# A change to a kernel

A Trainium2 kernel in Tile. Each change is traced through the code before it is run; then its result is given, and at the end why.

## The inputs

From the reference program:

~~~python
kernel_name = 'mk_gnn_resnorm_d1_gnn_r8_b32963'
def setup_inputs(seed: int=0):
    np.random.seed(seed)
    _w = jnp.asarray
    def _rec_inputs():
        import jax
        import jax.numpy as jnp
        _gk = jax.random.key(seed)
        x = -0.000202 + 1 * jax.random.normal(jax.random.fold_in(_gk, 1), (6250, 128), jnp.float32)
        src = jax.random.randint(jax.random.fold_in(_gk, 2), (100000,), 0, 6250, jnp.int32)
        dst = jax.random.randint(jax.random.fold_in(_gk, 3), (100000,), 0, 6250, jnp.int32)
        _o = jnp.argsort(dst, stable=True)
        src = src[_o]
        dst = dst[_o]
        edge_attr_4 = 0.000714719 + 1.00021 * jax.random.normal(jax.random.fold_in(_gk, 11), (100000, 4), jnp.float32)
        return (x, src, dst, edge_attr_4)
    x, src, dst, edge_attr_4 = _rec_inputs()
    def _L0_gnn_setup():
        import jax, jax.numpy as jnp
        import numpy as np
        N = 6250
        E = 100000
        H = 128
        ED = 4
        def layer_norm(x, g, b, eps=1e-05):
            mu = jnp.mean(x, axis=-1, keepdims=True)
            var = jnp.mean(jnp.square(x - mu), axis=-1, keepdims=True)
            return (x - mu) * jax.lax.rsqrt(var + eps) * g + b
        key = jax.random.key(seed)
        ks = jax.random.split(key, 12)
        def lin(k, fan_in, fan_out):
            bound = 1.0 / np.sqrt(fan_in)
            kw, kb = jax.random.split(k)
            W = jax.random.uniform(kw, (fan_in, fan_out), minval=-bound, maxval=bound, dtype=jnp.float32)
            b = jax.random.uniform(kb, (fan_out,), minval=-bound, maxval=bound, dtype=jnp.float32)
            return (W, b)
        node_features = jax.random.normal(ks[0], (N, H), dtype=jnp.float32)
        edge_index = jax.random.randint(ks[1], (2, E), 0, N, dtype=jnp.int32)
        edge_features = jax.random.normal(ks[2], (E, ED), dtype=jnp.float32)
        mW1, mb1 = lin(ks[3], 2 * H + ED, H)
        mW2, mb2 = lin(ks[4], H, H)
        uW1, ub1 = lin(ks[5], 2 * H, H)
        uW2, ub2 = lin(ks[6], H, H)
        ln_g = jnp.ones((H,), dtype=jnp.float32)
        ln_b = jnp.zeros((H,), dtype=jnp.float32)
        return {'node_features': node_features, 'edge_features': edge_features, 'mW1': mW1, 'mb1': mb1, 'mW2': mW2, 'mb2': mb2, 'uW1': uW1, 'ub1': ub1, 'uW2': uW2, 'ub2': ub2, 'ln_g': ln_g, 'ln_b': ln_b, 'edge_index': edge_index}
    _L0_gnn_all = _L0_gnn_setup()
    _L0_gnn_in = {k: v for k, v in _L0_gnn_all.items() if k in ('mW1', 'mb1', 'mW2', 'mb2', 'uW1', 'ub1', 'uW2', 'ub2', 'ln_g', 'ln_b')}
    del _L0_gnn_all
    return {'x': x, 'src': src, 'dst': dst, 'edge_attr_4': edge_attr_4, 'L0_gnn_mW1': _L0_gnn_in['mW1'], 'L0_gnn_mb1': _L0_gnn_in['mb1'], 'L0_gnn_mW2': _L0_gnn_in['mW2'], 'L0_gnn_mb2': _L0_gnn_in['mb2'], 'L0_gnn_uW1': _L0_gnn_in['uW1'], 'L0_gnn_ub1': _L0_gnn_in['ub1'], 'L0_gnn_uW2': _L0_gnn_in['uW2'], 'L0_gnn_ub2': _L0_gnn_in['ub2'], 'L0_gnn_ln_g': _L0_gnn_in['ln_g'], 'L0_gnn_ln_b': _L0_gnn_in['ln_b']}
~~~

## The kernel

This version passes the check below. Parts that the changes do not touch are left out, as marked.

~~~python
# ... lines 1 to 4 stand in the diff
from concourse.masks import make_identity
# ... lines 6 to 12 stand in the diff
ENG = mybir.EngineType
PSUM = bass.MemoryType.PSUM
DRAM = bass.MemoryType.DRAM
P = 128
EPS = 1e-5
IN_RANGE = "indices of nodes, which the reference takes to be in range"
@with_exitstack
def kernel_body(
    ctx: ExitStack,
    tc: tile.TileContext,
    x: bass.AP,
    src: bass.AP,
    dst: bass.AP,
    edge_attr: bass.AP,
    mW1: bass.AP,
    mb1: bass.AP,
    mW2: bass.AP,
# ... lines 30 to 37 left out
):
    nc = tc.nc
    N, H = x.shape
    E, ED = edge_attr.shape
    assert H == P and mW1.shape[0] == 2 * H + ED
    NT = -(-N // P)
    NP = NT * P
    G = 8
    GE = G * P
    NG = -(-E // GE)
    assert NG <= P
    W = 80
    NW = NP + W
    AW = 768
    K1 = W + ED
    RB = 14
    AHEAD = 4
    LEAD = 3
    RAW = 5
    NM = 4
    NST = 3
    NC = 10
    EC = E // NC
    EQ = 80
    EJ = EC // EQ
    TI = -(-E // P)
    SQ = 112
    SK = NG * G // SQ
    assert NG % RB == 0 and EC * NC == E and EJ * EQ == EC and SQ * SK == NG * G
    BN = 4
    batches = [(BN * k, BN) for k in range(NT // BN - 1)]
    rest_t = NT - BN * len(batches)
    batches += [(NT - rest_t, rest_t - 2), (NT - 2, 2)]
# ... lines 71 to 76 stand in the diff
        return [(i, min(g, n - i)) for i in range(0, n, g)]
    def tiles_of(g):
        return min(G, TI - g * G)
    def batch_of(g):
        return next(k for k in range(NB) if g <= last[k])
    def bcast(name, row):
        t = consts.tile([P, H], F32, name=name)
        nc.sync.dma_start(t, row.rearrange("(o f) -> o f", o=1).to_broadcast([P, H]))
# ... lines 85 to 90 stand in the diff
    ps = edges.enter_context(tc.tile_pool(name="edge_ps", bufs=2, space=PSUM))
    ps1 = edges.enter_context(tc.tile_pool(name="one_ps", bufs=1, space=PSUM))
    start = ExitStack()
    first = start.enter_context(tc.tile_pool(name="first", bufs=1, side="right"))
# ... lines 95 to 103 stand in the diff
    nf = N // P
    w1 = consts.tile([P, 2, H], F32, name="w1")
    xs, xT = {}, {}
    def load_x(eng, k, pool, **kw):
        i0, n = batches[k]
        xs[k] = pool.tile([P, BN, H], F32, **kw)
        if i0 + n > nf:
            nc.vector.memset(xs[k][:, nf - i0, :], 0.0)
            eng.dma_start(xs[k][: N - nf * P, nf - i0, :], x[nf * P :])
        n = min(n, nf - i0)
        eng.dma_start(
            xs[k][:, :n, :], x[i0 * P : (i0 + n) * P].rearrange("(i p) c -> p i c", p=P)
        )
    def load_first(k):
        eng = nc.sync if k % 2 else nc.scalar
        if k < 2:
            load_x(eng, k, node, name="x", bufs=3)
        else:
            load_x(eng, k, first, name=f"x{k}")
    load_first(0)
    load_first(1)
    nc.scalar.dma_start(w1, mW1[: 2 * H].rearrange("(s k) f -> k s f", k=P))
    for k in range(2, NB):
        load_first(k)
    ident = consts.tile([P, P], F32, name="ident")
# ... lines 129 to 136 stand in the diff
        n = k1 - k0
        src_n = first.tile([SQ, SK, P], F32, name="src_n")
        nc.vector.tensor_copy(src_n[:, :n], src_l[:, k0:k1])
        pt = wide()
        for k in range(n):
            nc.tensor.transpose(pt[:, k, :SQ], src_n[:, k, :], ident[:SQ, :SQ])
        nc.vector.tensor_copy(
            src_s[:, k0 * SQ : k1 * SQ].rearrange("c (k q) -> c k q", q=SQ), pt[:, :n, :SQ]
        )
# ... lines 146 to 151 stand in the diff
        if g >= NG:
            return
        rows[g] = gath.tile([P, G, H], F32, name="ga")
        for i in range(tiles_of(g)):
            nc.gpsimd.indirect_dma_start(
                out=rows[g][:, i, :],
                out_offset=None,
                in_=x if g < RAW else tab_a[:, :],
                in_offset=bass.IndirectOffsetOnAxis(ap=src_i[:, g, i : i + 1], axis=0),
            )
    for g in range(RAW - 1):
        fetch(g)
    floor_i = first.tile([1, NG], I32, name="floor_i")
    ceil_i = first.tile([1, (NB + 1) * G], I32, name="ceil_i")
    nc.gpsimd.iota(
        floor_i[:, 1:-1], pattern=[[BN * P, NG // G], [0, G]], base=0, channel_multiplier=0
    )
# ... lines 169 to 192 stand in the diff
    low = full // 32 * 32
    if rest:
        nc.vector.memset(dst_l[low:NG], N)
    nc.sync.dma_start(dst_l[:low], dst[: low * GE].rearrange("(p j) -> p j", j=GE))
    for k in range(low, full):
        nc.sync.dma_start(
            dst_l[k : k + 1], dst[k * GE : (k + 1) * GE].rearrange("(o j) -> o j", o=1)
        )
    if rest:
        nc.sync.dma_start(
# ... lines 203 to 217 stand in the diff
    nc.vector.memset(eps, EPS)
    zero = consts.tile([P, 1], F32, name="zero")
    nc.vector.memset(zero, 0.0)
    deg_g = consts.tile([W, NG], F32, name="deg_g")
    rel = consts.tile([P, NG, G], F32, name="rel")
    base_p = consts.tile([P, NG], F32, name="base_p")
# ... lines 224 to 229 stand in the diff
        return pt[0:1, :n]
    def destination_lists():
        base_c = first.tile([NG, 1], F32, name="base_c")
        nc.vector.tensor_copy(base_c, dst_l[:, 0:1])
        rel_n = first.tile([P, GE], F32, name="rel_n")[:NG]
        nc.vector.tensor_scalar(rel_n, dst_l, base_c, None, op0=OP.subtract)
        pt = wide()
        for i in range(G):
            nc.tensor.transpose(pt[:, i, :NG], rel_n[:, i * P : (i + 1) * P], ident[:NG, :NG])
        nc.vector.tensor_copy(rel.rearrange("c g i -> c i g"), pt[:, :, :NG])
        base_f = first.tile([1, NG], F32, name="base_f")
        row = to_row(base_c, NG)
        nc.vector.tensor_copy(base_f, row)
        p_b = narrow()
        nc.tensor.matmul(p_b[:, :NG], ones[0:1, :], base_f, start=True, stop=True)
        nc.vector.tensor_scalar(base_p, p_b[:, :NG], p_col, None, op0=OP.add)
        nc.vector.memset(floor_i[:, 0:1], 0)
        nc.vector.memset(floor_i[:, last[NB - 2] + 1 :], batches[NB - 1][0] * P)
        off = first.tile([1, NG], F32, name="off")
# ... lines 249 to 261 stand in the diff
        mid = (W - 1) / 2
# ... lines 263 to 269 stand in the diff
        nc.vector.tensor_scalar(worst[:, 1:2], worst[:, 1:2], -1.0, None, op0=OP.mult)
        nc.vector.tensor_reduce(worst[:, 2:3], off, AX.X, OP.max)
        nc.vector.tensor_scalar(worst[:, 2:3], worst[:, 2:3], float(W - AW), None, op0=OP.add)
        nc.vector.tensor_sub(lim, base_f, lim)
        nc.vector.tensor_reduce(worst[:, 3:4], lim, AX.X, OP.max)
        nc.vector.tensor_reduce(worst[:, 0:1], worst, AX.X, OP.max)
        nc.vector.tensor_scalar(bad_i, worst[:, 0:1], 0.0, None, op0=OP.is_gt)
    turn = edges.enter_context(tc.tile_pool(name="turn", bufs=1))
    ea_l = {}
    def attributes(c):
        t = turn.tile([EQ, EJ * ED], F32, name="ea_l")
        chunk = edge_attr[c * EC : (c + 1) * EC]
        nc.sync.dma_start(t, chunk.rearrange("(q j) d -> q (j d)", q=EQ))
        ea_l[c] = t
    def attribute_rows(c):
        t = turn.tile([EQ, ED, EJ], F32, name="ea_t")
        nc.scalar.copy(t, ea_l.pop(c).rearrange("q (j d) -> q d j", d=ED))
        to = ea_d[:, c * EC : (c + 1) * EC]
# ... lines 288 to 297 left out
    def by_node(t):
        return t[:NP].rearrange("(i p) f -> p i f", p=P)
    def turned_x(k, pt, pool, **kw):
        n = batches[k][1]
        for i in range(n):
            nc.tensor.transpose(pt[:, i, :], xs[k][:, i, :], ident)
        xT[k] = pool.tile([P, BN * P], F32, **kw)
        nc.scalar.copy(xT[k][:, : n * P], pt[:, :n, :].rearrange("p i f -> p (i f)"))
    def product(k, part, pm):
        n = batches[k][1]
        for i in range(n):
            nc.tensor.matmul(
                pm[:, i, :], xT[k][:, i * P : (i + 1) * P], w1[:, part, :], start=True, stop=True
            )
    def make_b(k):
        i0, n = batches[k]
        pm = bank()
        product(k, 1, pm)
        tb = node.tile([P, BN, H], F32, name="o")
        nc.vector.tensor_add(tb[:, :n], pm[:, :n], b1[:, None, :].to_broadcast([P, n, H]))
        nc.sync.dma_start(by_node(tab_b)[:, i0 : i0 + n, :], tb[:, :n])
# ... lines 319 to 327 stand in the diff
            turned_x(k, pt, node, name="xT", bufs=3)
        else:
            turned_x(k, pt, first, name="xT", bufs=2)
        return pt
    pt = {0: turned_first(0)}
    for k in range(NB):
        if k + 1 < NB:
            pt[k + 1] = turned_first(k + 1)
        make_a(k, pt.pop(k)[:, BN:])
        if k == 4:
# ... lines 338 to 343 stand in the diff
    zeros = first.tile([W, H], F32, name="zeros")
    nc.vector.memset(zeros, 0.0)
    nc.sync.dma_start(tab_b[NP:NW], zeros)
    pad = first.tile([ED, NG * GE - E], F32, name="pad")
    nc.vector.memset(pad, 0.0)
    nc.sync.dma_start(ea_d[:, E:], pad)
    w2 = consts.tile([P, H], F32, name="w2")
    u1 = consts.tile([P, 2, H], F32, name="u1")
    u2 = consts.tile([P, H], F32, name="u2")
    mb2_row = consts.tile([1, H], F32, name="mb2_row")
    mb2_col = consts.tile([P, 1], F32, name="mb2_col")
    ub1_col = consts.tile([P, 1], F32, name="ub1_col")
    wc = consts.tile([P, H], F32, name="wc")
    bc_row = consts.tile([1, H], F32, name="bc_row")
    ub2_row = consts.tile([1, BN, H], F32, name="ub2_row")
# ... lines 359 to 371 left out
    def merged():
        pt = narrow()
        nc.tensor.transpose(pt[:, :H], w2, ident)
        w2t = first.tile([P, H], F32, name="w2t")
        nc.scalar.copy(w2t, pt[:, :H])
        pw = narrow()
        nc.tensor.matmul(pw[:, :H], w2t, u1[:, 1, :], start=True, stop=True)
        nc.scalar.copy(wc, pw[:, :H])
        pb = narrow()
        nc.tensor.matmul(pb[0:1, :H], mb2_col, u1[:, 1, :], start=True, stop=True)
        nc.scalar.copy(bc_row, pb[0:1, :H])
    hbuf, stbuf = [], []
    for k in range(2):
        hbuf.append(consts.tile([P, G, H], F32, name=f"h{k}"))
# ... lines 386 to 391 stand in the diff
                of[0:1, g : g + RB],
                engines=(eng,),
                min_val=0,
                max_val=top,
                skip_runtime_bounds_check_because=IN_RANGE,
            )
            for k, v in enumerate(vals):
                to[g + k] = v
    def load(g):
# ... lines 401 to 411 stand in the diff
        n = tiles_of(g)
        nc.vector.tensor_scalar(
            stbuf[g % NST][:W],
            near.pop(g),
            base_p[:W, g : g + 1],
            0.0,
            op0=OP.is_equal,
            op1=OP.add,
            accum_out=deg_g[:, g : g + 1],
        )
        oh[g] = work.tile([P, G, W], F32, name="oh", bufs=3)
        nc.vector.tensor_tensor(
            oh[g][:, :n],
            w_row[:, None, :].to_broadcast([P, n, W]),
            rel[:, g, :n, None].to_broadcast([P, n, W]),
            op=OP.is_equal,
        )
    def turned_rows(g):
        ga = rows.pop(g)
        px = wide()
        for i in range(G):
            nc.tensor.transpose(px[:, i, :], ga[:, i, :], ident)
        xg[g] = first.tile([P, G, P], F32, name="xg", bufs=2)
        nc.vector.tensor_copy(xg[g], px)
    def before_rows(g):
        if g >= NG:
            return
        raw = g < RAW
        pre[g] = wide()
        st = stbuf[g % NST].rearrange("k (i c) -> k i c", i=G)
        for i in range(tiles_of(g)):
            nc.tensor.matmul(pre[g][:, i, :], st[:, i, :], mv[g % NM], start=True, stop=not raw)
            if raw:
                nc.tensor.matmul(
                    pre[g][:, i, :], xg[g][:, i, :], w1[:, 0, :], start=False, stop=True
                )
        xg.pop(g, None)
    def hidden(g):
        n = tiles_of(g)
        h = hbuf[g % 2]
        p = pre.pop(g)
        if g < RAW:
            nc.scalar.activation(h, p, AF.Silu)
            return
        s = rows.pop(g)
        nc.vector.tensor_add(s[:, :n], s[:, :n], p[:, :n])
# ... lines 458 to 464 stand in the diff
            nc.tensor.matmul(pt[:, :W], h[:, i, :], o[:, i, :], start=i == 0, stop=i == n - 1)
        return pt
    acc, deg = {}, {}
    def open_batch(k):
        acc[k] = node.tile([P, AW], F32, name="acc")
        deg[k] = node.tile([1, AW], F32, name="deg")
        c0 = 0
        if k:
            width = batches[k - 1][1] * P
            c0 = AW - width
            nc.scalar.copy(acc[k][:, :c0], acc[k - 1][:, width:])
            nc.scalar.copy(deg[k][:, :c0], deg[k - 1][:, width:])
        nc.scalar.copy(acc[k][:, c0:], zero.to_broadcast([P, AW - c0]))
        nc.scalar.copy(deg[k][:, c0:], zero[0:1].to_broadcast([1, AW - c0]))
    def add(g, pt):
        k = batch_of(g)
        for to, of in ((acc[k], pt[:, :W]), (deg[k], pt[0:1, P : P + W])):
            to = to[:, bass.ds(offs[g], W)]
            nc.vector.tensor_add(to, to, of)
        if g == last[k] and k + 1 < NB:
            open_batch(k + 1)
# ... lines 486 to 488 left out
    def moments(to, v, n):
        for i in range(n):
            st = node.tile([P, 6], F32, name="bn")
# ... lines 492 to 509 left out
        py = bank()
# ... lines 511 to 516 left out
    def inverse(*parts):
        r = node.tile([P, 2, 2 * BN], F32, name="r")
        lo, hi = parts[0][0], parts[-1][1]
# ... lines 520 to 525 left out
    def scaled(to, v, r, lo, n):
        for i in range(n):
            nc.scalar.activation(
# ... lines 529 to 531 left out
                bias=r[:, 1, lo + i : lo + i + 1],
                scale=r[:, 0, lo + i : lo + i + 1],
# ... lines 534 to 543 left out
    def node_o(k, r):
        i0, n = batches[k]
# ... lines 546 to 552 left out
        if i0 + n > nf:
            nc.scalar.dma_start(out[nf * P :], o[: N - nf * P, nf - i0, :])
    def node_stage(g):
        for k in range(NB - 1):
            if g == last[k]:
                node_u(k)
            if g == last[k] + 1:
                node_y(k)
            if g == last[k] + 2:
                r = inverse((0, 2 * BN))
                node_z(k, r)
                if k > 0:
                    node_o(k - 1, r)
        for k in range(2, NB):
            if g == G * k - G - 2:
                load_x(nc.sync, k, node, name="x", bufs=3)
            if g == G * k - G - 1:
# ... lines 570 to 609 stand in the diff
    node_u(k)
    junk = node.tile([P, 1], F32, name="junk", bufs=1)
    nc.scalar.activation(junk, eps, AF.Sqrt)
    node_y(k)
    r = inverse((0, 2 * BN))
    node_z(k, r)
    node_o(k - 1, r)
    r = inverse((BN, BN + n))
    node_o(k, r)
    edges.close()
    ub2_b, g_b, b_b = late["ub2"], late["g"], late["b"]
    def update(pool, acc, deg, x_sb, xT):
        with ExitStack() as nodes:
            keep = nodes.enter_context(tc.tile_pool(name=f"keep{pool}", bufs=1))
            work = nodes.enter_context(tc.tile_pool(name=f"node{pool}", bufs=2))
            ps = nodes.enter_context(tc.tile_pool(name=f"node_ps{pool}", bufs=2, space=PSUM))
            y = keep.tile([P, NT, H], F32, name="y")
            mv = keep.tile([P, NT, 2], F32, name="mv")
            BG = 4
            def moments(dst_mv, v):
                st = work.tile([P, 6], F32, name="st")
                nc.vector.bn_stats(st, v)
                nc.vector.bn_aggr(dst_mv, st)
            for i0, n in groups(NT, BG):
                cols = slice(i0 * P, (i0 + n) * P)
# ... lines 635 to 676 left out
            for i0, n in groups(NT, BO):
                cols = slice(i0, i0 + n)
# ... lines 679 to 683 left out
                for i in range(n):
                    nc.scalar.activation(
# ... lines 686 to 688 left out
                        bias=r[:, 1, i : i + 1],
                        scale=r[:, 0, i : i + 1],
# ... lines 691 to 698 left out
                for i in range(n):
                    nc.scalar.activation(
# ... lines 701 to 703 left out
                        bias=rz[:, 1, i : i + 1],
                        scale=rz[:, 0, i : i + 1],
# ... lines 706 to 709 left out
    with tc.If(bad > 0):
        with tc.tile_pool(name="all", bufs=1) as whole:
# ... lines 712 to 722 left out
            with tc.tile_pool(name="turned", bufs=2, space=PSUM) as turned:
                for i in range(NT):
                    pt = turned.tile([P, P], F32, name="pt")
# ... lines 726 to 728 left out
def general(tc, tab_a, tab_b, src_i, rel, base_p, ea_d, p_col, ident, mW1, acc, deg):
    nc = tc.nc
    NP, H = tab_a.shape
    _, NG, G = src_i.shape
    ED = ea_d.shape[0]
    GE = G * P
    WR = 144
    SPARE = NP
    NA = NP + P
    with ExitStack() as es:
        dram = es.enter_context(tc.tile_pool(name="g_dram", bufs=1, space=DRAM))
        keep = es.enter_context(tc.tile_pool(name="g_keep", bufs=1))
        ps = es.enter_context(tc.tile_pool(name="g_ps", bufs=1, space=PSUM))
        sums = dram.tile([NA, WR], F32, name="sums")
# ... lines 743 to 747 left out
        col_i = keep.tile([P, P], I32, name="col_i")
        nc.gpsimd.iota(col_i, pattern=[[1, P]], base=0, channel_multiplier=-1)
        nc.vector.tensor_scalar(below, col_i, 0.0, None, op0=OP.is_lt)
        spare = keep.tile([P, 1], F32, name="spare")
        nc.vector.tensor_scalar(spare, p_col, float(SPARE), None, op0=OP.add)
# ... lines 753 to 756 left out
        nc.vector.tensor_scalar(base_b, base_p, p_col, None, op0=OP.subtract)
# ... lines 758 to 763 left out
        with tc.For_i(0, NG, 1) as g:
# ... lines 765 to 772 left out
            ga = keep.tile([P, G, H], F32, name="ga")
# ... lines 774 to 782 left out
            pre = ps.tile([P, G, H], F32, name="pre")
# ... lines 784 to 795 left out
                same = keep.tile([P, P], F32, name="same")
                nc.vector.tensor_tensor(same, pd, d.to_broadcast([P, P]), op=OP.is_equal)
                before = keep.tile([P, P], F32, name="before")
# ... lines 799 to 819 left out
        for i in range(NP // P):
            part = keep.tile([P, WR], F32, name="part")
# ... lines 822 to 835 left out
def kernel(**inputs):
# ... lines 837 to 843 left out
    for name in _INS:
        a = _np.ascontiguousarray(inputs[name])
        arrays[f"in_{name}_dram"] = a
        args.append(nc.dram_tensor(f"in_{name}_dram", a.shape, _mybir.dt.from_np(a.dtype), kind="ExternalInput").ap())
    for i, (shape, dtype) in enumerate(_OUTS):
        dt = _mybir.dt.from_np(_np.dtype(dtype))
        args.append(nc.dram_tensor(f"out_{i}_dram", shape, dt, kind="ExternalOutput").ap())
# ... lines 851 to 855 left out
~~~

## The check

Each version is built for the chip and then run in the instruction-level simulator with its race detector on. The run must end, and the outputs must be finite and agree with the reference within bounds. A version can fail by a data race, a semaphore race, a deadlock, NaN or inf, wrong values, a read of memory that it has not written, or a refusal by the build. The simulator fills memory that was never written with NaN and refuses most reads of bytes that still belong to an earlier tile. Tile gives a tile its slot at its first write; tiles of one tag take their slots in the order in which the code first writes them, while other ready work may be reordered; a deadlock over slots is found when the kernel is built. The race detector takes semaphore waits and drains, with what follows from them, as order. Queue order serves between TensorE's matmuls and transposes, except in the row-tile case below; on another engine it does not order a compute instruction's write after an earlier compute instruction's read, whatever the distance. It also counts as data races, when nothing orders them, two engines on one PSUM bank and 32-partition quadrant, reads included; two matmuls from different row tiles of one tiling mode into one bank and quadrant; and two Pool instructions in which different Q7 cores both read or both write the same 16 partitions, the cores being counted from each operand's start partition. A wait on an engine's compute instruction covers its earlier compute instructions. Most reads of SBUF or PSUM bytes last written under another tensor's name are refused, padding included.

## Change 1, to the kernel above

~~~diff
--- before.py
+++ after.py
@@ -1,4 +1,5 @@
 from contextlib import ExitStack
+from math import ceil, floor, sqrt
 import concourse.bass as bass
 import concourse.tile as tile
 from concourse import mybir
@@ -6,7 +7,7 @@
 from concourse._compat import with_exitstack
 F32 = mybir.dt.float32
 I32 = mybir.dt.int32
-BF16 = mybir.dt.bfloat16
+F16 = mybir.dt.float16
 AF = mybir.ActivationFunctionType
 OP = mybir.AluOpType
 AX = mybir.AxisListType
@@ -71,6 +72,24 @@
     NB = len(batches)
     last = [G * k + G for k in range(NB - 2)] + [NG - 4, NG - 1]
     assert rest_t == 5 and last[NB - 3] == NG - 10
+    Q0, QD, QN = 12, 7, 12
+    by_sort = {Q0 + QD * q: q for q in range(QN)}
+    listed = [g for g in range(NG) if g not in by_sort]
+    R = QN * G
+    S0 = 96
+    HB = GE // 2
+    SLACK = 400.0
+    assert R % 32 == 0 and W <= S0 and S0 + G * ED == P and listed[RAW] == RAW
+    def ahead(g, n):
+        i = listed.index(g) + n
+        return listed[i] if i < len(listed) else NG
+    def window(b, half):
+        def edge(node, sign):
+            q = node * GE / N
+            return q + sign * (sqrt(16 * max(q - q * q / GE, 0.0) + SLACK) + 1.5)
+        lo = max(floor(edge(b * P, -1)), half * HB)
+        hi = min(ceil(edge(min(b * P + P - 1, N - 1), 1)) + 1, half * HB + HB)
+        return lo, hi
     consts = ctx.enter_context(tc.tile_pool(name="consts", bufs=1))
     dram = ctx.enter_context(tc.tile_pool(name="dram", bufs=1, space=DRAM))
     def groups(n, g):
@@ -85,6 +104,7 @@
         return t
     edges = ExitStack()
     edges.enter_context(tc.manual_schedule())
+    kept = edges.enter_context(tc.tile_pool(name="kept", bufs=1))
     gath = edges.enter_context(tc.tile_pool(name="gath", bufs=AHEAD + 2))
     work = edges.enter_context(tc.tile_pool(name="edge", bufs=2))
     node = edges.enter_context(tc.tile_pool(name="node", bufs=2))
@@ -95,9 +115,10 @@
     def wide():
         return ps.tile([P, G, P], F32, name="pre")
     def narrow():
-        return ps1.tile([P, 2 * P], F32, name="pt")
+        return misc[:, : 2 * P]
     def bank():
         return ps1.tile([P, BN, P], F32, name="pn")
+    misc = ps1.tile([P, HB], F32, name="misc")
     src_l = first.tile([SQ, SK, P], I32, name="src_l")
     nf_e = E // P
     nc.sync.dma_start(src_l[:, 0, :], src[: SQ * P].rearrange("(p c) -> p c", c=P))
@@ -129,8 +150,8 @@
     make_identity(nc, ident)
     w_row_i = first.tile([P, W], I32, name="w_row_i")
     nc.gpsimd.iota(w_row_i, pattern=[[1, W]], base=0, channel_multiplier=0)
-    p_col_i = first.tile([P, 1], I32, name="p_col_i")
-    nc.gpsimd.iota(p_col_i, pattern=[[0, 1]], base=0, channel_multiplier=1)
+    p_row_i = first.tile([P, G], I32, name="p_row_i")
+    nc.gpsimd.iota(p_row_i, pattern=[[P, G]], base=0, channel_multiplier=1)
     src_i = consts.tile([P, NG, G], I32, name="src_i")
     src_s = src_i.rearrange("c g i -> c (g i)")
     def source_lists(k0, k1):
@@ -146,6 +167,7 @@
     source_lists(0, 1)
     tab_a = dram.tile([NP, H], F32, name="tab_a")
     tab_b = dram.tile([NW, H], F32, name="tab_b")
+    sd = dram.tile([4, QN * GE], F16, name="sd")
     ea_d = dram.tile([ED, NG * GE], F32, name="ea_d")
     rows, bases, near = {}, {}, {}
     def fetch(g):
@@ -169,24 +191,9 @@
     nc.gpsimd.iota(
         ceil_i, pattern=[[BN * P, NB + 1], [0, G]], base=BN * P - W, channel_multiplier=0
     )
+    pos_i = first.tile([R, P], I32, name="pos_i")
+    nc.gpsimd.iota(pos_i, pattern=[[P, P]], base=0, channel_multiplier=P * P)
     fetch(RAW - 1)
-    nc.vector.memset(src_l[:, SK - 1, :], 0)
-    kf = (nf_e - SQ) // SQ
-    nc.sync.dma_start(
-        src_l[:, 1 : 1 + kf, :],
-        src[SQ * P : (1 + kf) * SQ * P].rearrange("(k p c) -> p k c", p=SQ, c=P),
-    )
-    q0 = nf_e - (1 + kf) * SQ
-    if q0:
-        nc.sync.dma_start(
-            src_l[:q0, SK - 1, :],
-            src[(1 + kf) * SQ * P : nf_e * P].rearrange("(p c) -> p c", c=P),
-        )
-    if E % P:
-        nc.sync.dma_start(
-            src_l[q0 : q0 + 1, SK - 1, : E - nf_e * P],
-            src[nf_e * P :].rearrange("(o c) -> o c", o=1),
-        )
     b1 = bcast("b1", mb1)
     dst_l = first.tile([P, GE], I32, name="dst_l")
     full, rest = divmod(E, GE)
@@ -203,15 +210,14 @@
             dst_l[full : full + 1, :rest], dst[full * GE :].rearrange("(o j) -> o j", o=1)
         )
     dst_l = dst_l[:NG]
-    mv = []
-    for k in range(NM):
-        t = consts.tile([K1, H], F32, name=f"mv{k}")
-        nc.sync.dma_start(t[W:], mW1[2 * H :])
-        mv.append(t)
-    w_row = ps1.tile([P, W], F32, name="w_row")
+    w_row = misc[:, 2 * P : 2 * P + W]
+    A = kept.tile([P, NT, H], F32, name="A")
     nc.vector.tensor_copy(w_row, w_row_i)
-    p_col = consts.tile([P, 1], F32, name="p_col")
-    nc.vector.tensor_copy(p_col, p_col_i)
+    p_rows = consts.tile([P, G], F32, name="p_rows")
+    nc.vector.tensor_copy(p_rows, p_row_i)
+    p_col = p_rows[:, 0:1]
+    p_less = consts.tile([P, G], F32, name="p_less")
+    nc.vector.tensor_scalar(p_less, p_row_i, -1.0, None, op0=OP.mult)
     ones = consts.tile([P, P], F32, name="ones")
     nc.vector.memset(ones, 1.0)
     eps = consts.tile([P, 1], F32, name="eps")
@@ -224,6 +230,8 @@
     base_i = consts.tile([1, NG], I32, name="base_i")
     off_i = consts.tile([1, NG], I32, name="off_i")
     bad_i = consts.tile([1, 1], I32, name="bad_i")
+    rel_s = consts.tile([P, QN, G], F32, name="rel_s")
+    apart = first.tile([R, 1], F32, name="apart")
     def to_row(col, n):
         pt = narrow()
         nc.tensor.transpose(pt[0:1, :n], col, ident[:n, :n])
@@ -249,13 +257,18 @@
         nc.vector.tensor_copy(off, floor_i)
         nc.vector.tensor_sub(off, base_f, off)
         nc.vector.tensor_scalar(off_i, off, 0.0, float(AW - W), op0=OP.max, op1=OP.min)
+        for g in by_sort:
+            if (g + 1) // G < (g + G // 2) // G:
+                nc.vector.memset(
+                    ceil_i[:, g + G // 2 : g + G // 2 + 1], BN * P * ((g + 1) // G + 1) - W
+                )
         nc.vector.memset(ceil_i[:, 84 + G // 2 :], batches[NB - 1][0] * P - W)
         nc.vector.memset(ceil_i[:, 92 + G // 2 :], NP)
         lim = first.tile([1, NG], F32, name="lim")
         nc.vector.tensor_copy(lim, ceil_i[:, G // 2 : G // 2 + NG])
         nc.vector.tensor_tensor(base_i, base_f, lim, op=OP.min)
         return rel_n, base_f, off, lim
-    def checks(rel_n, base_f, off, lim):
+    def checks(rel_n, base_f, off, lim, apart):
         far = first.tile([NG, 2], F32, name="far")
         nc.vector.tensor_reduce(far[:, 0:1], rel_n, AX.X, OP.max)
         nc.vector.tensor_reduce(far[:, 1:2], rel_n, AX.X, OP.min)
@@ -263,7 +276,9 @@
         nc.vector.tensor_scalar(far, far, -mid, None, op0=OP.add)
         nc.vector.tensor_mul(far, far, far)
         nc.vector.tensor_reduce(far[:, 0:1], far, AX.X, OP.max)
-        worst = first.tile([1, 4], F32, name="worst")
+        worst = first.tile([1, 5], F32, name="worst")
+        nc.vector.tensor_reduce(worst[:, 4:5], to_row(apart, R), AX.X, OP.max)
+        nc.vector.tensor_scalar(worst[:, 4:5], worst[:, 4:5], -SLACK, None, op0=OP.add)
         nc.vector.tensor_reduce(worst[:, 0:1], to_row(far[:, 0:1], NG), AX.X, OP.max)
         nc.vector.tensor_scalar(worst[:, 0:1], worst[:, 0:1], -mid * mid, None, op0=OP.add)
         nc.vector.tensor_reduce(worst[:, 1:2], off, AX.X, OP.min)
@@ -319,9 +334,8 @@
     def make_a(k, pm):
         i0, n = batches[k]
         product(k, 0, pm)
-        ta = first.tile([P, BN, H], F32, name="ta", bufs=3)
-        nc.vector.tensor_copy(ta[:, :n], pm[:, :n])
-        nc.sync.dma_start(by_node(tab_a)[:, i0 : i0 + n, :], ta[:, :n])
+        nc.vector.tensor_copy(A[:, i0 : i0 + n], pm[:, :n])
+        nc.sync.dma_start(by_node(tab_a)[:, i0 : i0 + n, :], A[:, i0 : i0 + n])
     def turned_first(k):
         pt = wide()
         if k < 2:
@@ -338,6 +352,28 @@
             attributes(0)
         if k == 6:
             attribute_rows(0)
+    nc.vector.memset(src_l[:, SK - 1, :], 0)
+    kf = (nf_e - SQ) // SQ
+    nc.sync.dma_start(
+        src_l[:, 1 : 1 + kf, :],
+        src[SQ * P : (1 + kf) * SQ * P].rearrange("(k p c) -> p k c", p=SQ, c=P),
+    )
+    q0 = nf_e - (1 + kf) * SQ
+    if q0:
+        nc.sync.dma_start(
+            src_l[:q0, SK - 1, :],
+            src[(1 + kf) * SQ * P : nf_e * P].rearrange("(p c) -> p c", c=P),
+        )
+    if E % P:
+        nc.sync.dma_start(
+            src_l[q0 : q0 + 1, SK - 1, : E - nf_e * P],
+            src[nf_e * P :].rearrange("(o c) -> o c", o=1),
+        )
+    mv = []
+    for k in range(NM):
+        t = consts.tile([K1, H], F32, name=f"mv{k}")
+        nc.sync.dma_start(t[W:], mW1[2 * H :])
+        mv.append(t)
     lists = destination_lists()
     make_b(0)
     make_b(1)
@@ -386,6 +422,9 @@
     for k in range(NST):
         stbuf.append(consts.tile([K1, GE], F32, name=f"st{k}"))
     offs = {}
+    def need_bases(g):
+        if g not in bases:
+            load_bases(g // RB * RB)
     def load_bases(g):
         for to, of, eng, top in ((bases, base_i, ENG.SP, NP), (offs, off_i, ENG.DVE, AW - W)):
             _, vals = nc.values_load_multi_w_load_instructions(
@@ -401,11 +440,10 @@
         if g >= NG:
             return
         destinations(g)
-        if g % RB == 0:
-            load_bases(g)
+        need_bases(g)
         nc.sync.dma_start(mv[g % NM][:W], tab_b[bass.ds(bases[g], W), :])
         nc.sync.dma_start(stbuf[g % NST][W:], ea_d[:, g * GE : (g + 1) * GE])
-    oh, pre, xg = {}, {}, {}
+    oh, pre, xg, h_s = {}, {}, {}, {}
     def matrices(g):
         if g >= NG:
             return
@@ -458,7 +496,7 @@
         nc.scalar.activation(h[:, :n], s[:, :n], AF.Silu)
     def sums(g):
         n = tiles_of(g)
-        h, o = hbuf[g % 2], oh.pop(g)
+        h, o = h_s.pop(g, None) or hbuf[g % 2], oh.pop(g)
         pt = narrow()
         nc.tensor.transpose(pt[0:1, P : P + W], deg_g[:, g : g + 1], ident[:W, :W])
         for i in range(n):
@@ -570,40 +608,380 @@
                 turned_x(k, bank(), node, name="xT", bufs=3)
             if g == G * k - G:
                 make_b(k)
+    def turned_lists():
+        picked = first.tile([P, QN, G], F32, name="picked")
+        nc.vector.tensor_copy(picked, src_i[:, Q0 : Q0 + QN * QD : QD, :])
+        pt = narrow()
+        nc.tensor.transpose(pt[:R, :P], picked.rearrange("c q i -> c (q i)"), ident)
+        again = first.tile([P, QN, G], F32, name="picked")
+        nc.vector.tensor_copy(again, rel[:, Q0 : Q0 + QN * QD : QD, :])
+        nc.tensor.transpose(pt[:R, P:], again.rearrange("c q i -> c (q i)"), ident)
+        return pt
+    def sort_steps():
+        src_q = first.tile([R, P], I32, name="src_q")
+        rel_q = first.tile([R, P], I32, name="rel_q")
+        sign = first.tile([R, 5], F32, name="sign")
+        keys = [first.tile([R, P], F32, name=f"key{k}") for k in range(3)]
+        halves = selected().rearrange("p (k c) -> p k c", k=2)[:R, :, :P]
+        natural = keys[2]
+        def fields(t, a, b):
+            m = {a: "x", b: "y"}
+            dims, d, free = [], P, "abc"
+            spec, sizes, cur = [], {}, 1
+            names = []
+            for k in range(6, -1, -1):
+                if k in m:
+                    if cur > 1:
+                        n = free[0]
+                        free = free[1:]
+                        names.append(n)
+                        sizes[n] = cur
+                        cur = 1
+                    names.append(m[k])
+                    sizes[m[k]] = 2
+                else:
+                    cur *= 2
+            if cur > 1:
+                n = free[0]
+                names.append(n)
+                sizes[n] = cur
+            v = t.rearrange("p (" + " ".join(names) + ") -> p " + " ".join(names), **sizes)
+            return v, names
+        def cut(t, a, u, b=None, w=None, turn=False):
+            v, names = fields(t, a, b)
+            at = [slice(None)]
+            for n in names:
+                if n == "x":
+                    at.append(u)
+                elif n == "y":
+                    at.append(1 - w if turn else w)
+                else:
+                    at.append(slice(None))
+            if turn and names and names[-1] not in "xy":
+                at[-1] = slice(None, None, -1)
+            return v[tuple(at)]
+        def make():
+            pt = turned_lists()
+            nc.vector.tensor_scalar(
+                pos_i, pos_i, GE * P - 1, None, op0=OP.bitwise_and
+            )
+            bit = first.tile([R, 3], I32, name="bit")
+            for k in range(3):
+                nc.vector.tensor_scalar(
+                    bit[:, k : k + 1], p_row_i[:R, 0:1], k, 1,
+                    op0=OP.logical_shift_right, op1=OP.bitwise_and,
+                )
+            nc.vector.tensor_scalar(sign[:, :3], bit, 2.0, -1.0, op0=OP.mult, op1=OP.add)
+            nc.vector.tensor_tensor(sign[:, 3:], sign[:, 0:2], sign[:, 1:3], op=OP.mult)
+            nc.vector.tensor_scalar(src_q, pt[:R, :P], float(GE), None, op0=OP.add)
+            nc.vector.tensor_copy(rel_q, pt[:R, P:])
+            nc.vector.scalar_tensor_tensor(
+                rel_q, rel_q, P - 1, pos_i, op0=OP.bitwise_and, op1=OP.bitwise_or
+            )
+            first_key = keys[2].bitcast(I32)
+            nc.vector.scalar_tensor_tensor(
+                first_key, src_q, 18, rel_q, op0=OP.logical_shift_left, op1=OP.bitwise_or
+            )
+            split(None)
+        at = [0]
+        def split(s):
+            k = at[0] % 2
+            b = 0 if s is None else 6
+            for u, to in ((0, keys[k]), (1, halves[:, k])):
+                if s is None:
+                    nc.vector.tensor_copy(cut(to, b, u), cut(natural, b, u))
+                else:
+                    nc.vector.tensor_scalar(
+                        cut(to, b, u), cut(natural, b, u), sign[:, s : s + 1], None, op0=OP.mult
+                    )
+        def stage(d, nxt, turn):
+            k = at[0] % 2
+            lo, hi = keys[k], halves[:, k]
+            at[0] += 1
+            to = keys[1 - k], halves[:, 1 - k]
+            for u, op in ((0, OP.min), (1, OP.max)):
+                if nxt is None:
+                    nc.vector.tensor_tensor(
+                        cut(natural, d, u), cut(lo, d, 0), cut(hi, d, 1), op=op
+                    )
+                    continue
+                for w in (0, 1):
+                    nc.vector.tensor_tensor(
+                        cut(to[w], d, u, nxt, w),
+                        cut(lo, d, 0, nxt, w),
+                        cut(hi, d, 1, nxt, w, turn),
+                        op=op,
+                    )
+        def signed(s):
+            nc.vector.tensor_scalar(natural, natural, sign[:, s : s + 1], None, op0=OP.mult)
+        def across(x, turn):
+            other = keys[0]
+            nc.vector.stream_shuffle(other, natural, [p ^ x for p in range(32)])
+            nc.vector.scalar_tensor_tensor(
+                natural, other[:, ::-1] if turn else other, -1.0, natural, op0=OP.mult, op1=OP.max
+            )
+        todo = [make]
+        for level in range(1, 11):
+            if level > 7:
+                x = (1 << (level - 7)) - 1
+                plan = [(x, True, level - 8)] + [(1 << k, False, k) for k in range(level - 9, -1, -1)]
+                s = None
+                for x, turn, k in plan:
+                    if s is None:
+                        todo.append(lambda k=k: signed(k))
+                    else:
+                        todo.append(lambda k=k: signed(3 + k))
+                    s = k
+                    todo.append(lambda x=x, turn=turn: across(x, turn))
+                todo.append(lambda: split(0))
+            top = min(level, 7) - 1
+            for d in range(top, -1, -1):
+                if d:
+                    nxt = d - 1
+                elif level < 7:
+                    nxt = level
+                else:
+                    nxt = None
+                turn = level <= 7 and d == top and d > 0
+                todo.append(lambda d=d, nxt=nxt, turn=turn: stage(d, nxt, turn))
+        def spread():
+            k = natural.bitcast(I32)
+            U = first.tile([R, 4, P], I32, name="fields")
+            for f, (by, mask) in enumerate(((18, GE - 1), (10, P - 1), (7, G - 1), (0, P - 1))):
+                nc.vector.tensor_scalar(
+                    U[:, f, :], k, by, mask, op0=OP.logical_shift_right, op1=OP.bitwise_and
+                )
+            V = first.tile([R, 4, P], F16, name="fields16")
+            nc.vector.tensor_copy(V, U)
+            nc.sync.dma_start(sd.rearrange("f (p c) -> p f c", c=P), V)
+            rel_q = first.tile([R, P], F32, name="rel_back")
+            nc.vector.tensor_copy(rel_q, U[:, 3])
+            pt = narrow()
+            nc.tensor.transpose(pt[:, :R], rel_q, ident[:R, :R])
+            nc.vector.tensor_copy(rel_s.rearrange("c q i -> c (q i)"), pt[:, :R])
+        def distance():
+            node_i = first.tile([R, P], I32, name="node_i")
+            nc.vector.tensor_scalar(
+                node_i, natural.bitcast(I32), 18, None, op0=OP.logical_shift_right
+            )
+            q = keys[0]
+            nc.vector.tensor_scalar(
+                q, node_i, -float(GE), GE / N, op0=OP.add, op1=OP.mult
+            )
+            d = keys[1]
+            nc.vector.scalar_tensor_tensor(
+                d, pos_i, -1.0 / P, q, op0=OP.mult, op1=OP.add
+            )
+            nc.vector.tensor_mul(d, d, d)
+            s = first.tile([R, P], F32, name="spare")
+            nc.vector.tensor_scalar(s, q, 16.0 / GE, -16.0, op0=OP.mult, op1=OP.add)
+            nc.vector.tensor_mul(s, s, q)
+            nc.vector.tensor_add(d, d, s)
+            nc.vector.tensor_reduce(apart, d, AX.X, OP.max)
+        return todo + [spread, distance]
+    sel = []
+    def prepare():
+        pool = edges.enter_context(tc.tile_pool(name="sel", bufs=1, side="right"))
+        t = {
+            "O": lambda: pool.tile([P, G // 2, HB], F32, name="O", bufs=2),
+            "sc": lambda: pool.tile([P, 2, GE], F16, name="sc"),
+            "ar": lambda: pool.tile([P, GE], F16, name="ar"),
+            "h": lambda: pool.tile([P, G, H], F32, name="h_s"),
+            "hT": lambda: pool.tile([P, HB], F32, name="hT"),
+            "oh": lambda: pool.tile([P, G, W], F32, name="oh_s"),
+        }
+        t["Oc"] = pool.tile([P, GE], F32, name="Oc")
+        t["st"] = pool.tile([P, GE], F32, name="st_s")
+        t["mv"] = pool.tile([P, H], F32, name="mv_s")
+        t["at"] = pool.tile([P, P], F32, name="at_s")
+        t["col"] = pool.tile([P, 1], F32, name="a_col")
+        col_i = pool.tile([P, 1], I32, name="a_col_i")
+        nc.vector.memset(t["st"][S0 - 32 : S0], 0.0)
+        nc.vector.memset(t["mv"][S0 - 32 : S0], 0.0)
+        nc.vector.memset(t["at"][:, :S0], 0.0)
+        nc.vector.tensor_scalar(
+            col_i, p_row_i[:, 0:1], 2, None, op0=OP.logical_shift_right
+        )
+        nc.vector.tensor_scalar(t["col"], col_i, float(-S0 // ED), None, op0=OP.add)
+        for i in range(G):
+            nc.sync.dma_start(t["mv"][S0 + ED * i : S0 + ED * i + ED], mW1[2 * H :])
+        sel.append(t)
+    now = {}
+    def load_sorted(g):
+        t, q = sel[0], by_sort[g]
+        cols = slice(q * GE, (q + 1) * GE)
+        need_bases(g)
+        now["sc"] = t["sc"]()
+        nc.sync.dma_start(
+            now["sc"], sd[0:2, cols].rearrange("(o f) e -> o f e", o=1).to_broadcast([P, 2, GE])
+        )
+        now["ar"] = t["ar"]()
+        nc.sync.dma_start(now["ar"][:W], sd[3:4, cols].to_broadcast([W, GE]))
+        nc.sync.dma_start(now["ar"][S0:], sd[2:3, cols].to_broadcast([P - S0, GE]))
+        nc.sync.dma_start(
+            t["at"][:, S0:],
+            edge_attr[g * GE : (g + 1) * GE].rearrange("(c a) d -> c (a d)", a=G),
+        )
+        nc.sync.dma_start(t["mv"][:W], tab_b[bass.ds(bases[g], W), :])
+    def sorted_matrices(g):
+        t = sel[0]
+        nc.vector.tensor_scalar(
+            t["st"][:W],
+            now["ar"][:W],
+            p_col[:W],
+            0.0,
+            op0=OP.is_equal,
+            op1=OP.add,
+            accum_out=deg_g[:, g : g + 1],
+        )
+        nc.vector.tensor_scalar(t["Oc"], now["sc"][:, 1], p_col, None, op0=OP.is_equal)
+    def picks(c):
+        half, r0 = c // 2, c % 2 * (G // 2)
+        O = sel[0]["O"]()
+        key = now["sc"][:, 0, half * HB : (half + 1) * HB]
+        for j in range(G // 2):
+            r = r0 + j
+            if j < 2:
+                nc.vector.tensor_scalar(
+                    O[:, j], key, p_rows[:, r : r + 1], None, op0=OP.is_equal
+                )
+            else:
+                nc.scalar.activation(O[:, j], key, AF.Square, bias=p_less[:, r : r + 1])
+        nc.scalar.activation(O[:, 2:], O[:, 2:], AF.Relu, bias=ones[:, 0:1], scale=-1.0)
+        now[c] = O
+    def selected():
+        return ps1.tile([P, HB], F32, name="po")
+    def attribute_part(half):
+        t = sel[0]
+        cols = slice(half * HB, (half + 1) * HB)
+        px = ps1.tile([P, HB], F32, name="px")
+        nc.tensor.matmul(px, t["at"], t["Oc"][:, cols], start=True, stop=True)
+        nc.vector.scalar_tensor_tensor(
+            t["st"][S0:, cols], now["ar"][S0:, cols], t["col"][S0:], px[S0:],
+            op0=OP.is_equal, op1=OP.mult,
+        )
+    def begin_half(half):
+        t = sel[0]
+        now["po"] = selected()
+        nc.tensor.matmul(
+            now["po"], t["mv"], t["st"][:, half * HB : (half + 1) * HB], start=True, stop=False
+        )
+    def select(c):
+        half, r0 = c // 2, c % 2 * (G // 2)
+        O, po = now.pop(c), now["po"]
+        todo = []
+        for b in range(NT):
+            if r0 <= b % G < r0 + G // 2:
+                lo, hi = window(b, half)
+                if lo < hi:
+                    todo.append((b, lo - half * HB, hi - half * HB))
+        for i, (b, lo, hi) in enumerate(todo):
+            nc.tensor.matmul(
+                po[:, lo:hi], A[:, b, :], O[:, b % G - r0, lo:hi],
+                start=False, stop=c % 2 == 1 and i == len(todo) - 1,
+            )
+    def sorted_hidden():
+        now["hT"] = sel[0]["hT"]()
+        nc.scalar.activation(now["hT"], now.pop("po"), AF.Silu)
+    def turned_hidden(g, half):
+        if half == 0:
+            h_s[g] = sel[0]["h"]()
+        px = ps1.tile([P, HB], F32, name="px")
+        hT = now.pop("hT")
+        for i in range(G // 2):
+            nc.tensor.transpose(px[:, i * P : (i + 1) * P], hT[:, i * P : (i + 1) * P], ident)
+        nc.scalar.copy(
+            h_s[g][:, half * G // 2 : (half + 1) * G // 2].rearrange("p i f -> p (i f)"), px
+        )
+    def sorted_oh(g):
+        oh[g] = sel[0]["oh"]()
+        nc.vector.tensor_tensor(
+            oh[g],
+            w_row[:, None, :].to_broadcast([P, G, W]),
+            rel_s[:, by_sort[g], :, None].to_broadcast([P, G, W]),
+            op=OP.is_equal,
+        )
+    def sorted_before(g):
+        k = next((k for k in by_sort if g < k <= g + 6), None)
+        d = None if k is None else k - g
+        if d == 3:
+            select(0)
+            attribute_part(1)
+        if d == 4:
+            attribute_part(0)
+        if d == 2:
+            select(1)
+            sorted_hidden()
+        if d == 1:
+            turned_hidden(k, 0)
+            select(2)
+        if d == 6:
+            load_sorted(k)
+        if d == 5:
+            sorted_matrices(k)
+        if d in (5, 4, 3, 2):
+            picks(5 - d)
+        if d == 1:
+            sorted_oh(k)
+    def sorted_behind(g):
+        k = next((k for k in by_sort if g < k <= g + 6), None)
+        d = None if k is None else k - g
+        if d == 4:
+            begin_half(0)
+        if d == 2:
+            begin_half(1)
     open_batch(0)
     for g in range(2):
         load(g)
         matrices(g)
     load(2)
     turned_rows(0)
+    todo = None
     for g in range(NG):
         if g == 2:
             weights()
         if g == 5:
             merged()
         if g == 6:
-            checks(*lists)
-            source_lists(1, SK)
+            checks(*lists, apart)
             start.close()
+            prepare()
         for c in range(1, NC):
             if g == max(1, c * EC // GE - 8):
                 attributes(c)
             if g == max(1, c * EC // GE - 8) + 1:
                 attribute_rows(c)
+        if g in by_sort:
+            select(3)
+            sorted_hidden()
+            turned_hidden(g, 1)
+            add(g, sums(g))
+            node_stage(g)
+            continue
         if g + AHEAD >= RAW:
-            fetch(g + AHEAD)
+            fetch(ahead(g, AHEAD))
         if g < RAW:
             if g + 1 < RAW:
                 turned_rows(g + 1)
             before_rows(g)
-        load(g + LEAD)
+        load(ahead(g, LEAD))
         hidden(g)
-        matrices(g + 2)
+        matrices(ahead(g, 2))
+        if g == 0:
+            source_lists(1, SK)
+            todo = sort_steps()
+        if g < RAW:
+            n = -(-len(todo) // (RAW - g))
+            for step in todo[:n]:
+                step()
+            todo = todo[n:]
         if g + 1 >= RAW:
-            before_rows(g + 1)
+            before_rows(ahead(g, 1))
         if g == NG - 1:
             node_x(NB - 1)
+        sorted_before(g)
         add(g, sums(g))
+        sorted_behind(g)
         node_stage(g)
     k = NB - 1
     n = batches[k][1]
~~~

### Trace

1. Hunks in order, no judgement.
 - Imports add `ceil, floor, sqrt`; BF16 becomes F16.
 - `by_sort` = {12, 19, ..., 89}, `listed` = the other groups. `ahead()` steps through `listed`, and `window()` bounds sorted positions.
 - Pool `kept` holds A (49*512 = 25088 B per partition). `narrow()` becomes a view of one `misc` bank, with w_row at columns 256..335.
 - `p_col_i` becomes `p_row_i`. DRAM `sd` and iota `pos_i` are new. The src_l remainder loads and `mv` move later.
 - `rel_s`, `apart` and the ceil_i memsets are added; `checks` takes `apart`. `make_a` writes A in place of `ta`.
 - `need_bases` and `h_s` are added, then the sort functions, the `sel` pool and the sorted pipeline.
 - The main loop uses `ahead(...)` for fetch, load, matrices and before_rows.

2. PSUM. "pre" is [128,8,128] F32 = 4 KiB = 2 banks, times 2 bufs = 4 banks. misc, pn, po and px take 1 each. The total is 8, exactly the PSUM size. Does a `narrow()` matmul destroy w_row in the same bank? `start=True` clears bits, not data, and w_row is only read afterwards by VectorE. The Trainium skill's PSUM page says unwritten bytes of the region stay. Data survives; `misc` is one tile, so accesses to its bank by two engines are ordered.

3. Sort key. `(src + 1024) << 18` is at most 7273<<18, below 2^31. Its float exponent field runs from 32 to about 227, so every key is a normal positive float and min/max order them as integers. `pos_i & 131071` puts the position in bits 7..16, rel in 0..6. No overlap.

4. Sort network. `split(None)` puts bit 0 = 0 into keys[0] and bit 0 = 1 into halves[:,0]. Level 1 is `stage(0, 1, False)` and writes keys[1] and halves[:,1] by bit 1. Level 2 begins with `stage(1, 0, True)`, which reads the hi half with y = 1-w: a flip merge. Level 7 ends with nxt=None in `natural`. Level 8 is signed(0), across(1, turn): a partition with bit 0 clear holds -v and gets max(-w,-v) = -min, its partner the max. Level 10 runs x=7, then 2, then 1, with sign[4] and sign[3] changing the sign frame; `split(0)` removes the last sign. Each stage has one PSUM input (`hi`) and one SBUF input (`lo`), which is legal. The sort ends ascending.

5. Selection fields. The fields are src&1023, pos>>3, pos&7 and rel; all are below 1024, exact in F16. For `at`, column 96+4a+d holds attribute d of edge 8c+a, and `col` = (p>>2)-24 = a. st rows 80..95 and mv rows 80..95 are zeroed by the memsets from 64 to 96. `ar[80:96]` is never written; is it read? The reads are `[:W]` and `[S0:]`: no.

6. Windows. Blocks b and b+8 share a key, about 168 sorted positions apart. A window reaches at most about 68 positions outside its block's 21, so b+8's earliest edge, near +101, lies above +89. `apart` sends worse data to the general path.

7. Pick tiles, for group 12. At d=5 and d=4, picks(0) and picks(1) fill both O slots. d=3 runs select(0) before picks(2); d=2 runs select(1) before picks(3). begin_half(1) follows sorted_hidden of half 0. The two slots suffice, and po is read before it is rewritten.

8. Moved loads. source_lists(1,SK) runs at g=0; the first fetch needing groups from 14 on comes later. source_lists(0,1) covers 112 columns = groups 0..13. The sort's last step falls in g=4, before `start.close()` at g=6.

9. tab_b for the early load_sorted(g) at g-6: make_b(k) has run when 8k-8 < g-6, so k <= (g+1)//8, which is what the new ceil memset encodes. load(20) now runs at g=16, before make_b(3); its base is near 1280, under the 1536 where batch 3 starts. For this data the table rows are present.

10. Ring buffers indexed by g. `stbuf[g % NST]` has NST = 3, and LEAD = 3. In the old code, iteration g loaded g+3 into the slot of g, whose before_rows had run at g-1. Does this survive skipping? At g=8: load(11), slot 2; before_rows(9), slot 0. At g=9: `ahead(9, 3)` = listed[12] = 13, as 12 is missing. load(13) writes `stbuf[1][W:]` from ea_d of group 13. Later in the same iteration, `before_rows(ahead(9, 1))` = before_rows(10) reads `stbuf[10 % NST]`, which is stbuf[1].

11. Could something still keep group 10's attributes? matrices(10), at g=8, wrote only `[:W]`. `stbuf` entries are fixed consts tiles, so no rotation gives a new slot. Dependencies keep code order, so the matmul waits for group 13's DMA and then reads its attributes. Nothing races; the data is simply the wrong group's.

12. Next trip, g=10: load(14), slot 2, precedes before_rows(11), slot 2. The same fault. At g=11: load(15), slot 0, and before_rows(13), slot 1: apart again. The middle case g=16 has load(20), slot 2, before before_rows(17), slot 2. The last case, sorted 89: at g=86 load(90), slot 0, before before_rows(87), slot 0. So two groups ahead of each of 12 sorted ones, 24 of 98, use foreign attributes.

13. Does `mv[g % NM]` suffer as well? NM = 4: load(13) at g=9 takes slot 1, last used by group 9 at g=8. load(14) takes slot 2 after before_rows(10). mv is sound. The st `[:W]` rows are also sound: matrices(13) runs at g=10, after before_rows(10).

14. Size. Attribute weights are bounded by 1/sqrt(260) = 0.062 over 4 unit-variance attributes, so pre-activations shift by about 0.1 against about 0.6. Summed over some 16 edges and passed through two weight products, this leaves output errors of order 0.01 to 0.1 in about a quarter of the nodes. They are finite, and far above fp32 rounding. The bound itself is not printed, so a loose one might admit them.

15. Weighing. No race, slot cycle or unwritten read was found in the printed lines. The full SBUF sum cannot be formed. The certain fault on every schedule is the stbuf slot overwritten one listed step early. The forecast is finite wrong values, with doubt only over the tolerance.

Verdict before the run: it gives wrong values (chance of passing: 22 in 100).

### Result

The version deadlocked.

~~~text
DeadlockException: Deadlock detected!
Tile ga_1497 (needed by I-1500, InstDMACopy from kernel.py::178) is waiting for a slot of tag 'ga' (without tag= or offset=, a tile's tag is its name) of pool 'gath' (bufs=6); all of that tag's slots are held by ga_1028, ga_1135, ga_1267, ga_1365, ga_1428, ga_920.
If the tiles on a line above must be live at the same time, raise bufs= for their tag or give some of them another tag.
  line 1229, in kernel: with _tile.TileContext(nc) as tc:
~~~

## Trying a fix

Pool `gath` has six slots, held by ga_920 through ga_1428, and ga_1497, written by I-1500 at `fetch`, finds none. By the spacing of the ids this is likely `fetch(13)` at g=8, with groups 6 to 11 holding. Group 6's tile is freed by `hidden(6)`, whose add follows `prepare()` on VectorE. There `start.close()` has freed `first`, yet `col_i` still reads `p_row_i`, a tile of `first`; earlier memsets fill `sel`, likely on those bytes. They wait for its last use, queued behind them. The added shift sets this off. A repair must let `p_row_i` outlive `first`; `consts` does so and keeps the integer shift. Separately, steps 10 to 12 hold: `stbuf` must rotate by place in `listed`, without a fourth buffer.

~~~diff
--- before.py
+++ after.py
@@ -151,5 +151,5 @@
     w_row_i = first.tile([P, W], I32, name="w_row_i")
     nc.gpsimd.iota(w_row_i, pattern=[[1, W]], base=0, channel_multiplier=0)
-    p_row_i = first.tile([P, G], I32, name="p_row_i")
+    p_row_i = consts.tile([P, G], I32, name="p_row_i")
     nc.gpsimd.iota(p_row_i, pattern=[[P, G]], base=0, channel_multiplier=1)
     src_i = consts.tile([P, NG, G], I32, name="src_i")
@@ -443,5 +443,5 @@
         need_bases(g)
         nc.sync.dma_start(mv[g % NM][:W], tab_b[bass.ds(bases[g], W), :])
-        nc.sync.dma_start(stbuf[g % NST][W:], ea_d[:, g * GE : (g + 1) * GE])
+        nc.sync.dma_start(stbuf[listed.index(g) % NST][W:], ea_d[:, g * GE : (g + 1) * GE])
     oh, pre, xg, h_s = {}, {}, {}, {}
     def matrices(g):
@@ -450,5 +450,5 @@
         n = tiles_of(g)
         nc.vector.tensor_scalar(
-            stbuf[g % NST][:W],
+            stbuf[listed.index(g) % NST][:W],
             near.pop(g),
             base_p[:W, g : g + 1],
@@ -477,5 +477,5 @@
         raw = g < RAW
         pre[g] = wide()
-        st = stbuf[g % NST].rearrange("k (i c) -> k i c", i=G)
+        st = stbuf[listed.index(g) % NST].rearrange("k (i c) -> k i c", i=G)
         for i in range(tiles_of(g)):
             nc.tensor.matmul(pre[g][:, i, :], st[:, i, :], mv[g % NM], start=True, stop=not raw)
~~~

With `p_row_i` in `consts`, no printed read of a `first` tile follows `start.close()`, so VectorE can pass `prepare()` and free group 6's rows. The move adds 32 bytes per partition to `consts`. Indexing by `listed` makes each load take the slot whose matmuls ran one listed step earlier, so three buffers suffice. The full SBUF total is unknown, and the sort and selection have not yet run; those carry most of the remaining doubt. Chance of passing: 62 in 100.

The patched version passed the check.

The run confirms that the patched version builds and passes; it was not run on a chip. The longer life of `p_row_i` cures the cycle and gives up only 32 bytes per partition after `start.close()`. The three `stbuf` hunks were not tested alone, nor was the guessed placement of tiles. "one listed step earlier" is false for groups 0 to 4: there `before_rows(g)` precedes `load` in the same iteration. The two uses of "must" before the patch are too strict. Taking the shift into a `consts` tile before `start.close()` would also end the late read, and a fourth `stbuf` buffer indexed by `g`, as `mv` has, would also keep the groups apart if it fitted.

## Why change 1 failed

The rule comes from the pool scopes in the code. A tile of `first` is released only after all its accessors, and a tile placed on its bytes waits for that release. Before the change, the iota column `p_col_i` was read only while `first` was open, to fill `p_col` in `consts`, so no such cycle could form.

The second rule is that buffers indexed by hand get no protection from rotation: Tile orders the accesses as the code writes them, even when the write brings another group's data. `g % NST` was safe while every group number was visited in turn.

On a chip. The build stops while the instructions are being ordered, so no program exists and nothing reaches a chip.

The trace in hindsight. Step 5 accepted "`col` = (p>>2)-24 = a" from its arithmetic, without asking which pool `p_row_i` belongs to. Step 8 even named "`start.close()` at g=6", but checked only the sort against it. The printed lines showed the late read: `start.close()` stands directly before `prepare()`, whose body reads `p_row_i`. Step 15's "No race, slot cycle or unwritten read was found" rested on no list of the reads of `first` tiles after the close.

Step 10's "whose before_rows had run at g-1" is false for groups 0 to 4, whose `before_rows(g)` ran in iteration g, just before the load. The rest of steps 10 to 12 recounts correctly, 24 of 98 groups included. Whether that overwrite alone fails the check is not shown: the build stopped before any values existed, and the patched version mends it together with the cycle. Step 14's estimate of output errors of 0.01 to 0.1 stands against no printed bound. Step 15 called the overwrite "The certain fault on every schedule" and forecast wrong values from it, though a build deadlock comes first.

To carry over. When one pool is closed and another is opened on the same side, list every later read of the closed pool's tiles, including small constants read while the new pool is being set up. Under a manual schedule, such a read placed behind writes to the reused space can close a cycle that surfaces as a shortage in an unrelated tag.
